# A change to a kernel

A Trainium2 kernel in raw Bass. Each change is traced through the code before it is run; then its result is given, and at the end why.

## The inputs

The reference program's inputs, by name, type and shape:

~~~text
x: float32 [4, 256, 128]
ctx_768: float32 [4, 256, 96]
mask_BxS2_bk0: bool [4, 256]
g_xattn: float32 [1]
g_ffn: float32 [1]
L0_xattn_ln_x_g: float32 [96]
L0_xattn_ln_x_b: float32 [96]
L0_xattn_ln_l_g: float32 [128]
L0_xattn_ln_l_b: float32 [128]
L0_xattn_qn_g: float32 [64]
L0_xattn_kn_g: float32 [64]
L0_xattn_Wq: float32 [128, 128]
L0_xattn_Wkv: float32 [256, 96]
L0_xattn_Wlkv: float32 [256, 128]
L0_xattn_Wo: float32 [128, 128]
L0_xattn_bo: float32 [128]
L0_ffn_expert_sel: float32 [32, 128]
L0_ffn_keys: float32 [32, 128, 64]
L0_ffn_values: float32 [32, 64, 128]
~~~

## The kernel

This version passes the check below. Parts that the changes do not touch are left out, as marked.

~~~python
from contextlib import ExitStack
import numpy as np
import concourse.bass as bass
from concourse import mybir
P = 128
ALU = mybir.AluOpType
ACT = mybir.ActivationFunctionType
F32 = mybir.dt.float32
F32R = mybir.dt.float32r
BF16 = mybir.dt.bfloat16
U8 = mybir.dt.uint8
B, S, D, DC = 4, 256, 128, 96
HEADS, DH = 2, 64
E, F = 32, 64
TOP = 4
# ... lines 16 to 22 stand in the diff
BT = S // P
KT = 2 * BT
HALF = 2
# ... lines 26 to 32 stand in the diff
LN_EPS = 1e-5
RMS_EPS = 1e-8
BIG = 2.0 ** 100
SATURATED = 16.6355323
SENTINEL = -3.0e38
TAKEN = -1.0e38
WOA = D + 1
# ... lines 40 to 62 stand in the diff
    up 0.2, up 0.3, stats_mid 3, up 0.4, low_values 0, up 0.5, low_values 1, select 2, up 0.6, low_values 2,
    up 0.7, low_values 3, norm_mid 3, up 0.8, low_values 4, up 0.9, low_values 5, turn_mid 3, up 0.10,
    low_values 6, up 0.11, low_values 7, select 3, up 0.12, up 0.13, up 0.14, up 0.15, up 1.0, up 1.1, split 1.0,
    up 1.2, split 1.1, finish 0, up 1.3, split 1.2, up 1.4, split 1.3, up 1.5, split 1.4, up 1.6, split 1.5,
    up 1.7, split 1.6, up 1.8, split 1.7, up 1.9, split 1.8, up 1.10, split 1.9, up 1.11, split 1.10, up 1.12,
# ... lines 68 to 89 stand in the diff
        at = tuple(int(i) for i in at.split("."))
        yield stage, at if len(at) > 1 else at[0]
def gated_block(nc, x_in, ctx_in, wa_in, wb_in, mask_in, keys_in, values_in, out):
    with ExitStack() as ctx:
        def sb(name, shape, dt=F32):
            return ctx.enter_context(nc.sbuf_tensor(name, shape, dt))
        def sem(name):
            return ctx.enter_context(nc.semaphore(name))
        vecs_x = sb("vecs_x", [P, VECS + NT * D])
# ... lines 99 to 105 stand in the diff
        ident = sb("ident", [P, P])
        ident_b = sb("ident_b", [P, P], BF16)
        shift_l = sb("shift_l", [SH, B, KT * P], BF16)
# ... lines 109 to 112 left out
        sel_hi, sel_lo = sb("sel_hi", [P, E], F32R), sb("sel_lo", [P, E], F32R)
# ... lines 114 to 117 left out
        var_in = sb("var_in", [P, B, KT])
        ln_in = sb("ln_in", [P, B, KT])
        rs_in = sb("rs_in", [P, B, 4, KT])
# ... lines 121 to 128 stand in the diff
        ln_qk = sb("ln_qk", [P, B, NR])
        rs_qk = sb("rs_qk", [P, B, 4, NR])
        qk = sq
        kT_hi, kT_lo = sb("kT_hi", [P, B, KT * P], F32R), sb("kT_lo", [P, B, KT * P], F32R)
        qT_hi, qT_lo = sb("qT_hi", [P, B, S], F32R), sb("qT_lo", [P, B, S], F32R)
        gq = sb("gq", [P, 1])
# ... lines 135 to 142 stand in the diff
        bn_mid = sb("bn_mid", [P, B, BT, 6])
        mv_mid = sb("mv_mid", [P, B, BT, 2])
        ln_mid = sb("ln_mid", [P, B, BT])
# ... lines 146 to 160 left out
        hid_hi, hid_lo = sb("hid_hi", [P, RING, HN], F32R), sb("hid_lo", [P, RING, HN], F32R)
        yT = xn[:, :, :].rearrange("p (h t) d -> p h (t d)", h=HALF)
# ... lines 163 to 171 stand in the diff
        in_x = [sem(f"in_x{i}") for i in range(len(LOADS))]
        in_cx = [sem(f"in_cx{i}") for i in range(len(LOADS))]
        in_wa, in_wb, in_mask = sem("in_wa"), sem("in_wb"), sem("in_mask")
        in_keys, in_values = sem("in_keys"), sem("in_values")
        out_done = sem("out_done")
        ident_zero, ident_ready, ident_b_ready = sem("ident_zero"), sem("ident_ready"), sem("ident_b_ready")
# ... lines 178 to 184 stand in the diff
        var_ready, xn_ready = sem("var_ready"), sem("xn_ready")
        ms_ready, qk_ready = sem("ms_ready"), sem("qk_ready")
        qk_lo_ready = sem("qk_lo_ready")
        max_taken, mx_ready, shift_set = sem("max_taken"), sem("mx_ready"), sem("shift_set")
        mid_ready, var_mid_ready, xm_ready, xm_lo_ready = sem("mid_ready"), sem("var_mid_ready"), sem("xm_ready"), sem("xm_lo_ready")
        logit_ready, gates_ready = sem("logit_ready"), sem("gates_ready")
        hid_ready, hid_lo_ready = sem("hid_ready"), sem("hid_lo_ready")
        res_ready = sem("res_ready")
        keys_hi_ready, values_hi_ready = sem("keys_hi_ready"), sem("values_hi_ready")
# ... lines 194 to 208 stand in the diff
            return bank[3][:, S * b:S * b + S] if b < HB else bank[3 + b][:, 0:S]
        def vec(v):
            return vecs_x[:, v:v + 1]
        block = ctx.enter_context(nc.Block())
        @block.sync
        def _(sp):
            for i, t in enumerate(LOADS):
                cols = slice(VECS + D * t.start if i else 0, VECS + D * t.stop)
                sp.dma_start(vecs_x[:, cols], x_in[:, cols]).then_inc(in_x[i], 16)
                sp.dma_start(cx[:, t, :], ctx_in[:, t, :]).then_inc(in_cx[i], 16)
# ... lines 219 to 227 stand in the diff
                for b in range(HB * h, HB * h + HB):
                    sp.wait_ge(gateT_ready, b + 1)
                    sp.dma_start(gate_rows[:, S * b:S * b + S], gateT[:, b, :]).then_inc(rows_out[h], 16)
                sp.wait_ge(rows_out[h], 16 * HB)
# ... lines 232 to 238 stand in the diff
                                 gate_rows[2 * c:2 * c + 2, HN * h:HN * (h + 1)].unsqueeze(1).to_broadcast([2, F, HN])).then_inc(gated_in[n % SLOTS], 16)
            for b in range(B):
                t = slice(BT * b, BT * b + BT)
                sp.wait_ge(res_ready, b + 1)
# ... lines 243 to 245 left out
        def _(pool):
            pool.memset(ident[:, :], 0.0).then_inc(ident_zero, 1)
            pool.wait_ge(ident_zero, 1)
# ... lines 249 to 255 stand in the diff
            pool.wait_ge(zeros_ready, 3)
            for i, row in enumerate(range(32, SH, DH)):
                pool.memset(shift_l[row:row + 1, :, S:], 0.0).then_inc(shift_rows, 1)
                pool.wait_ge(shift_rows, i + 1)
# ... lines 260 to 270 left out
        def _(dve):
# ... lines 272 to 275 left out
                dve.wait_ge(dve_step, steps[0])
            def newton(y, v, w):
# ... lines 278 to 283 stand in the diff
                for row in range(32, SH, DH):
                    dve.tensor_copy(shift_l[row:row + 1, :, 0:S], mask_b[row:row + 1, :, 0:S]).then_inc(shift_mask_ready, 1)
# ... lines 286 to 289 left out
            def low_values(q):
                part = slice(PIECE * q, PIECE * (q + 1))
                dve.wait_ge(values_hi_ready, q // 2 + 1)
                dve.tensor_tensor(v_lo[:, part], values[:, part], v_hi[:, part].bitcast(F32), ALU.subtract).then_inc(values_lo_ready, 1)
# ... lines 294 to 300 stand in the diff
                for t in range(BT):
                    dve.bn_stats(bn_in[:, b, t, :], x[:, BT * b + t, :])
                dve.wait_ge(in_cx[min(b, 2)], 16)
                for t in range(BT):
                    last = dve.bn_stats(bn_in[:, b, BT + t, :], cx[:, BT * b + t, :])
                then(last)
                for t in range(KT):
                    last = dve.bn_aggr(mv_in[:, b, t, :], bn_in[:, b, t, :])
# ... lines 309 to 312 left out
            def norm_in(b):
# ... lines 314 to 320 left out
                for t in range(BT):
                    j = BT * b + t
                    dve.tensor_scalar(cn[:, j, :], cx[:, j, :], mv_in[:, b, BT + t, 0:1],
                                      rs_in[:, b, 3, BT + t:BT + t + 1], ALU.subtract, ALU.mult).then_inc(xn_ready, 1)
                if b == 0:
# ... lines 326 to 350 stand in the diff
                for i in range(BT * HEADS):
                    n = BT * HEADS * b + i
# ... lines 353 to 360 left out
                dve.tensor_scalar(shift_c[:, b, :, 0:SH:DH], mx[:, b, :, :], -1.0, None, ALU.mult).then_inc(mx_ready, 1)
            def turn_max(b):
                dve.wait_ge(mxT_done, b + 1)
                dve.tensor_copy(shift_r[:, b, :], bank_of(b, TURN_MAX)[0:SH, :].bitcast(BF16)[:, 0:S]).then_inc(shift_set, 1)
# ... lines 365 to 371 stand in the diff
                for t in range(BT):
                    j = BT * b + t
                    last = dve.scalar_tensor_tensor(x_mid0[:, j, :], bank_of(b, OUT + t)[:, 0:D], rsum[:, j, 0:1],
                                                    x[:, j, :], ALU.mult, ALU.add)
                then(last)
                for t in range(BT):
                    j = BT * b + t
                    dve.scalar_tensor_tensor(x_mid[:, j, :], bank_of(b, OUT + t)[:, WOA:WOA + D], rsum[:, j, 1:2],
                                             x_mid0[:, j, :], ALU.mult, ALU.add).then_inc(mid_ready, 1)
            def stats_mid(b):
                dve.wait_ge(mid_ready, BT * (b + 1))
                for t in range(BT):
                    last = dve.bn_stats(bn_mid[:, b, t, :], x_mid[:, BT * b + t, :])
# ... lines 385 to 387 left out
            def norm_mid(b):
# ... lines 389 to 394 left out
                for t in range(BT):
                    j = BT * b + t
# ... lines 397 to 406 stand in the diff
                dve.tensor_tensor(xm_lo[:, b, :], bank_of(b, TURN_MID)[:, 0:S], xm_hi[:, b, :].bitcast(F32),
                                  ALU.subtract).then_inc(xm_lo_ready, 1)
            def select(b):
                t = slice(BT * b, BT * b + BT)
                tiles = range(BT * b, BT * b + BT)
# ... lines 412 to 417 left out
                for j in tiles:
                    last = dve.max(top[:, j, :], logit[:, j, 0:E])
                then(last)
                then(dve.tensor_copy(want[:, t, 0:TOP], top[:, t, 0:TOP]))
                for j in tiles:
                    last = dve.match_replace(left[:, j, :], want[:, j, :], logit[:, j, :], SENTINEL)
# ... lines 424 to 450 left out
            def finish(h):
                for b in range(HB * h, HB * h + HB):
                    t = slice(BT * b, BT * b + BT)
                    dve.wait_ge(resT_done, HB if h == 0 else b + 1)
                    dve.scalar_tensor_tensor(res[:, t, :].rearrange("p t d -> p (t d)"), turned(b),
                                             tanh_g[:, 1:2], x_mid[:, t, :].rearrange("p t d -> p (t d)"),
                                             ALU.mult, ALU.add).then_inc(res_ready, 1)
            run = {"stats_in": stats_in, "norm_in": norm_in, "sum_qk": sum_qk, "norm_qk": norm_qk,
# ... lines 459 to 465 stand in the diff
        @block.scalar
        def _(act):
# ... lines 468 to 473 left out
            def stats_in(b):
# ... lines 475 to 479 left out
                start_rsqrt(rs_in[:, b, 0, :], ln_in[:, b, :], var_in[:, b, :], y0_in)
            def turn_in(b):
# ... lines 482 to 505 stand in the diff
                act.activation(k_hi[:, QUARTER * q:QUARTER * (q + 1)], keys[:, QUARTER * q:QUARTER * (q + 1)],
                               ACT.Copy).then_inc(keys_hi_ready, 1)
            def split_values(q):
# ... lines 509 to 512 left out
            def sum_qk(b):
                act.wait_ge(ms_ready, b + 1)
                start_rsqrt(rs_qk[:, b, 0, :], ln_qk[:, b, :], ms[:, b, :], y0_qk)
            def turn_qk(b):
# ... lines 517 to 539 stand in the diff
                act.wait_ge(var_mid_ready, BT * (b + 1))
                start_rsqrt(rs_mid[:, b, 0, :], ln_mid[:, b, :], mv_mid[:, b, :, 1], y0_mid, eps[:, 0:1])
            def turn_mid(b):
                act.wait_ge(xmT_done, b + 1)
                act.activation(xm_hi[:, b, :], bank_of(b, TURN_MID)[:, 0:S], ACT.Copy).then_inc(xm_hi_ready, 1)
            def select(b):
# ... lines 546 to 550 left out
            def turn_gates(b):
                act.wait_ge(gateT_done, b + 1)
                act.activation(gateT[:, b, :], bank_of(b, TURN_GATES)[0:E, 0:S], ACT.Copy).then_inc(gateT_ready, 1)
            def split(h, c):
# ... lines 555 to 560 left out
            def finish(h):
                act.wait_ge(down_done, EC * (h + 1))
                for i in range(HB):
                    part = slice(S * i, S * i + S)
# ... lines 565 to 571 stand in the diff
                run[stage](at)
        @block.tensor
        def _(pe):
# ... lines 575 to 581 left out
            def warm(i):
# ... lines 583 to 591 stand in the diff
                pe.wait_ge(xn_ready, KT * (b + 1))
                for t in range(BT):
                    last = pe.transpose(bk[0:DC, S + P * t:S + P * t + P], cn[:, BT * b + t, :], ident[:, :])
                last.then_inc(inT_done, 1)
# ... lines 596 to 623 stand in the diff
                    n, t, a = BT * HEADS * b + i, i // HEADS, i % HEADS
                    if i < 2:
                        pe.wait_ge(qk_lo_ready, 2 * b + i + 1)
                    else:
                        pe.wait_ge(max_taken, n - 1)
                    rows = slice(DH * a, DH * a + DH)
                    pe.matmul(bank_of(b, ROW_MAX + i)[:, :], qT_hi[rows, b, P * t:P * t + P], kT_hi[rows, b, :],
                              start=True, stop=True).then_inc(max_done, 1)
            def turn_max(b):
# ... lines 633 to 635 left out
                bk = bank_of(b, TURN_MAX)[0:SH, :].bitcast(BF16)
                for t in range(BT):
                    last = pe.transpose(bk[:, P * t:P * t + P], shift_c[:, b, t, :], ident_b[:, :])
                last.then_inc(mxT_done, 1)
            def weights(b, i):
                n = HEADS * b + i
                if n == 0:
                    pe.wait_ge(shift_mask_ready, HEADS)
                    pe.wait_ge(zeros_ready, 3)
                    pe.wait_ge(shift_rows, HEADS)
                if i == 0:
                    pe.wait_ge(shift_set, b + 1)
                else:
                    pe.wait_ge(prob_ready, 2 * n)
                for t in range(2 * i, 2 * i + 2):
                    cols, keys_t = slice(S * (t % 2), S * (t % 2) + S), slice(P * t, P * t + P)
                    rows = [slice(DH * a, DH * a + DH) for a in range(HEADS)]
                    o = [head_bank(b, a)[:, cols] for a in range(HEADS)]
                    for a in range(HEADS):
                        shift = slice(DH * a, DH * a + 33)
                        pe.matmul(o[a], shift_l[shift, b, keys_t], shift_r[shift, b, :], start=True, stop=False)
                    for a in range(HEADS):
                        pe.matmul(o[a], kT_lo[rows[a], b, keys_t], qT_hi[rows[a], b, :], start=False, stop=False)
                    for a in range(HEADS):
                        pe.matmul(o[a], kT_hi[rows[a], b, keys_t], qT_lo[rows[a], b, :], start=False, stop=False)
                    for a in range(HEADS):
# ... lines 662 to 685 stand in the diff
                    pe.wait_ge(xm_ready, j + 1)
                    last = pe.transpose(bank_of(b, TURN_MID)[:, P * t:P * t + P], xm[:, j, :], ident[:, :])
                last.then_inc(xmT_done, 1)
            def select(b):
# ... lines 690 to 693 left out
                for t in range(BT):
                    tt = slice(P * t, P * t + P)
                    last = product(bank_of(b, SELECT)[:, E * t:E * t + E], (xm_hi[:, b, tt], xm_lo[:, b, tt]),
                                   (sel_hi[:, :], sel_lo[:, :]), True, True)
                last.then_inc(logit_done, 1)
            def turn_gates(b):
# ... lines 700 to 721 left out
            def down(h, c):
# ... lines 723 to 726 left out
                if n < WHOLE:
                    pe.wait_ge(hid_ready, n + 1)
                    last = pe.matmul(bank[ACC_BANK[h]][:, :], values[:, cc], hid[:, n % 3, :],
                                     start=(c == 0), stop=(c == EC - 1))
                else:
# ... lines 732 to 736 left out
                    last = product(bank[ACC_BANK[h]][:, :], (v_hi[:, cc], v_lo[:, cc]),
                                   (hid_hi[:, m % RING, :], hid_lo[:, m % RING, :]), c == 0, c == EC - 1)
                last.then_inc(down_done, 1)
            def finish(h):
                for b in range(HB * h, HB * h + HB):
                    pe.wait_ge(yT_ready, HB if h == 0 else b + 1)
                    for t in range(BT):
                        col = S * (b % HB) + P * t
# ... lines 745 to 751 stand in the diff
                run[stage](at)
def kernel(**inputs):
# ... lines 754 to 757 left out
    def tiles(t):
# ... lines 759 to 764 left out
    for h in range(HEADS):
        vecs[DH * h:DH * h + DH, V_QG] = a["L0_xattn_qn_g"]
        vecs[DH * h:DH * h + DH, V_KG] = a["L0_xattn_kn_g"]
# ... lines 768 to 782 stand in the diff
        "wa_in": wa,
        "wb_in": wb,
# ... lines 785 to 794 left out
~~~

## The check

Each version is built for the chip and then run in the instruction-level simulator with its race detector on. The run must end, and the outputs must be finite and agree with the reference within bounds. A version can fail by a data race, a semaphore race, a deadlock, NaN or inf, wrong values, a read of memory that it has not written, or a refusal by the build. The simulator fills memory that was never written with NaN and refuses most reads of bytes that still belong to an earlier tile.

## Change 1, to the kernel above

~~~diff
--- before.py
+++ after.py
@@ -16,7 +16,7 @@
 SH = 97
 EC = E * F // P
 QUARTER = EC * P // 4
-WARM_UP = 2
+WARM_UP = 1
 RING = 4
 WHOLE = 16
 NT = B * S // P
@@ -26,7 +26,6 @@
 HB = B // HALF
 HT = NT // HALF
 HN = HT * P
-G = 6
 SLOTS = 6
 PIECE = EC * P // 8
 NR = KT * HEADS + BT * HEADS
@@ -40,23 +39,23 @@
 PE_ORDER = """
     warm 0, warm 1, warm 2, warm 3, warm 4, warm 5, warm 6, warm 7, warm 8, warm 9, warm 10, warm 11, warm 12,
     warm 13, warm 14, warm 15, warm 16, warm 17, warm 18, warm 19, warm 20, warm 21, warm 22, warm 23, turn_in 0,
-    project 0, turn_in 1, project 1, turn_qk 0, turn_in 2, row_max 0, project 2, turn_max 0, turn_qk 1,
-    weights 0.0, turn_in 3, weights 0.1, turn_qk 2, row_max 1, project 3, row_max 2, turn_max 1, attend 0.0,
-    attend 0.1, weights 1.0, turn_max 2, out_proj 0, turn_qk 3, weights 1.1, weights 2.0, attend 1.0, attend 1.1,
-    row_max 3, out_proj 1, turn_max 3, turn_mid 0, weights 2.1, weights 3.0, turn_mid 1, select 0, attend 2.0,
-    attend 2.1, select 1, out_proj 2, weights 3.1, turn_gates 0, turn_gates 1, attend 3.0, attend 3.1, up 0.0,
-    turn_mid 2, out_proj 3, up 0.1, up 0.2, up 0.3, down 0.0, up 0.4, down 0.1, up 0.5, select 2, down 0.2,
-    up 0.6, down 0.3, up 0.7, down 0.4, up 0.8, down 0.5, turn_mid 3, up 0.9, down 0.6, up 0.10, down 0.7,
-    up 0.11, turn_gates 2, select 3, down 0.8, up 0.12, down 0.9, up 0.13, down 0.10, up 0.14, down 0.11,
-    turn_gates 3, up 0.15, down 0.12, up 1.0, down 0.13, down 0.14, up 1.1, down 0.15, up 1.2, up 1.3, finish 0,
-    down 1.0, up 1.4, down 1.1, up 1.5, up 1.6, down 1.2, up 1.7, down 1.3, up 1.8, down 1.4, up 1.9, down 1.5,
-    up 1.10, down 1.6, up 1.11, up 1.12, down 1.7, up 1.13, down 1.8, up 1.14, down 1.9, up 1.15, down 1.10,
-    down 1.11, down 1.12, down 1.13, down 1.14, down 1.15, finish 1
+    project 0, fold 0, turn_in 1, project 1, vlat 0, vctx 0, vlat 1, vctx 1, turn_qk 0, turn_in 2, row_max 0,
+    vlat 2, vctx 2, project 2, turn_max 0, turn_qk 1, weights 0.0, turn_in 3, weights 0.1, turn_qk 2, row_max 1,
+    vlat 3, vctx 3, project 3, row_max 2, turn_max 1, attend 0.0, attend 0.1, weights 1.0, turn_max 2, turn_qk 3,
+    weights 1.1, weights 2.0, attend 1.0, attend 1.1, row_max 3, turn_max 3, turn_mid 0, weights 2.1,
+    weights 3.0, turn_mid 1, select 0, attend 2.0, attend 2.1, select 1, weights 3.1, turn_gates 0, turn_gates 1,
+    attend 3.0, attend 3.1, up 0.0, turn_mid 2, up 0.1, up 0.2, up 0.3, down 0.0, up 0.4, down 0.1, up 0.5,
+    select 2, down 0.2, up 0.6, down 0.3, up 0.7, down 0.4, up 0.8, down 0.5, turn_mid 3, up 0.9, down 0.6,
+    up 0.10, down 0.7, up 0.11, turn_gates 2, select 3, down 0.8, up 0.12, down 0.9, up 0.13, down 0.10, up 0.14,
+    down 0.11, turn_gates 3, up 0.15, down 0.12, up 1.0, down 0.13, down 0.14, up 1.1, down 0.15, up 1.2, up 1.3,
+    finish 0, down 1.0, up 1.4, down 1.1, up 1.5, up 1.6, down 1.2, up 1.7, down 1.3, up 1.8, down 1.4, up 1.9,
+    down 1.5, up 1.10, down 1.6, up 1.11, up 1.12, down 1.7, up 1.13, down 1.8, up 1.14, down 1.9, up 1.15,
+    down 1.10, down 1.11, down 1.12, down 1.13, down 1.14, down 1.15, finish 1
 """
 DVE_ORDER = """
-    stats_in 0, norm_in 0, stats_in 1, norm_in 1, stats_in 2, sum_qk 0, norm_in 2, norm_qk 0, sum_qk 1,
-    turn_qk 0, shift_mask 0, row_max 0, norm_qk 1, stats_in 3, turn_max 0, norm_in 3, sum_qk 2, turn_qk 1,
-    norm_qk 2, row_max 1, turn_qk 2, row_max 2, turn_max 1, scale_wo 0, sum_qk 3, norm_qk 3, turn_max 2,
+    ones_row 0, stats_in 0, norm_in 0, scale_wo 0, stats_in 1, norm_in 1, stats_in 2, sum_qk 0, norm_in 2,
+    norm_qk 0, sum_qk 1, turn_qk 0, shift_mask 0, row_max 0, norm_qk 1, stats_in 3, turn_max 0, norm_in 3,
+    sum_qk 2, turn_qk 1, norm_qk 2, row_max 1, turn_qk 2, row_max 2, turn_max 1, sum_qk 3, norm_qk 3, turn_max 2,
     out_proj 0, stats_mid 0, norm_mid 0, turn_qk 3, row_max 3, out_proj 1, stats_mid 1, turn_max 3, turn_mid 0,
     norm_mid 1, turn_mid 1, low_keys 0, low_keys 1, low_keys 2, low_keys 3, low_keys 4, low_keys 5, low_keys 6,
     low_keys 7, select 0, select 1, out_proj 2, stats_mid 2, norm_mid 2, up 0.0, out_proj 3, up 0.1, turn_mid 2,
@@ -68,22 +67,25 @@
     split 1.11, up 1.13, split 1.12, up 1.14, split 1.13, up 1.15, split 1.14, split 1.15, finish 1
 """
 ACT_ORDER = """
-    stats_in 0, turn_in 0, stats_in 1, project 0, stats_in 2, turn_in 1, sum_qk 0, project 1, turn_qk 0,
-    turn_in 2, split_keys 0, sum_qk 1, split_keys 1, project 2, stats_in 3, split_keys 2, weights 0.0, turn_qk 1,
-    sum_qk 2, turn_in 3, split_keys 3, weights 0.1, turn_qk 2, project 3, attend 0.0, attend 0.1, sum_qk 3,
-    weights 1.0, turn_qk 3, stats_mid 0, weights 1.1, weights 2.0, attend 1.0, attend 1.1, stats_mid 1,
-    turn_mid 0, weights 2.1, weights 3.0, turn_mid 1, select 0, attend 2.0, attend 2.1, select 1, weights 3.1,
-    turn_gates 0, turn_gates 1, stats_mid 2, attend 3.0, attend 3.1, turn_mid 2, split_values 0, split_values 1,
-    split_values 2, split_values 3, stats_mid 3, select 2, turn_mid 3, turn_gates 2, select 3, turn_gates 3,
-    split 1.0, finish 0, split 1.1, split 1.2, split 1.3, split 1.4, split 1.5, split 1.6, split 1.7, split 1.8,
-    split 1.9, split 1.10, split 1.11, split 1.12, split 1.13, split 1.14, split 1.15, finish 1
+    stats_in 0, turn_in 0, fold 0, stats_in 1, project 0, stats_in 2, turn_in 1, sum_qk 0, project 1, vlat 0,
+    vctx 0, vlat 1, vctx 1, turn_qk 0, turn_in 2, split_keys 0, sum_qk 1, split_keys 1, vlat 2, vctx 2,
+    project 2, stats_in 3, split_keys 2, weights 0.0, turn_qk 1, sum_qk 2, turn_in 3, split_keys 3, weights 0.1,
+    turn_qk 2, vlat 3, vctx 3, project 3, sum_qk 3, weights 1.0, turn_qk 3, stats_mid 0, weights 1.1,
+    weights 2.0, stats_mid 1, turn_mid 0, weights 2.1, weights 3.0, turn_mid 1, select 0, select 1, weights 3.1,
+    turn_gates 0, turn_gates 1, stats_mid 2, turn_mid 2, split_values 0, split_values 1, split_values 2,
+    split_values 3, stats_mid 3, select 2, turn_mid 3, turn_gates 2, select 3, turn_gates 3, split 1.0, finish 0,
+    split 1.1, split 1.2, split 1.3, split 1.4, split 1.5, split 1.6, split 1.7, split 1.8, split 1.9,
+    split 1.10, split 1.11, split 1.12, split 1.13, split 1.14, split 1.15, finish 1
 """
-A_LAT, A_CTX = 0, G * DH
-A_COLS = A_CTX + 4 * DH
+A_LAT, A_CTX = 0, 4 * DH
+A_SEL = A_CTX + HEADS * DH
+A_COLS = A_SEL + E
 V_LG, V_LB, V_CG, V_CB, V_QG, V_KG, V_GX, V_GF = range(8)
 VECS = 8
-B_WO, B_SEL = 0, HEADS * WOA
-B_COLS = B_SEL + E
+B_LV, B_CV = 0, HEADS * D
+B_WO = B_CV + HEADS * (DC + 1)
+B_ONE = B_WO + HEADS * D
+B_COLS = B_ONE + P
 def stages(order):
     for entry in order.split(","):
         stage, at = entry.split()
@@ -99,7 +101,8 @@
         x = vecs_x[:, VECS:].rearrange("p (t d) -> p t d", t=NT)
         cx = sb("cx", [P, NT, DC])
         wa = sb("wa", [P, A_COLS])
-        wb = sb("wb", [P, B_COLS])
+        wb = sb("wb", [DH + 1, B_COLS])
+        folded = sb("folded", [P, 2 * HEADS * D])
         mask_u8 = sb("mask_u8", [P, B, S], U8)
         keys = sb("keys", [P, EC * P])
         values = sb("values", [P, EC * P])
@@ -121,8 +124,8 @@
         xn = sb("xn", [P, NT, D])
         cn = cx
         inT = sb("inT", [P, SLOTS // 2, B, S])
-        xnT, cnT = inT[:, 0, :, :], inT[0:DC, 1, :, :]
-        proj = sb("proj", [P, B, KT, G, DH + 1])
+        xnT, cnT = inT[:, 0, :, :], inT[0:DC + 1, 1, :, :]
+        vw = sb("vw", [P, B, KT, HEADS, WOA])
         sq = sb("sq", [P, B, NR, DH])
         ss = sb("ss", [P, B, NR])
         ms = sb("ms", [P, B, NR])
@@ -135,8 +138,7 @@
         junk = sb("junk", [P, 2, KT * P], BF16)
         mx = sb("mx", [P, B, BT, HEADS])
         shift_c = sb("shift_c", [P, B, BT, SH], BF16)
-        prob = sb("prob", [P, 2, KT, S])
-        oT = sb("oT", [DH + 1, 2, HEADS, S])
+        prob = sb("prob", [P, 2, HEADS, KT, S])
         rsum = sb("rsum", [P, NT, HEADS])
         x_mid0 = sb("x_mid0", [P, NT, D])
         x_mid = sb("x_mid", [P, NT, D])
@@ -163,9 +165,11 @@
         res = x_mid0
         bank = [ctx.enter_context(nc.psum_tensor(f"bank{i}", [P, 512], F32)) for i in range(8)]
         H_BANK, ACC_BANK = (0, 1, 2), (3, 7)
-        TURN_IN, PROJECT, TURN_QK, ROW_MAX, TURN_MAX, UNITS, OUT, TURN_MID, SELECT, TURN_GATES = 0, 1, 4, 6, 10, 11, 17, 19, 20, 21
+        TURN_IN, PROJECT, TURN_QK, ROW_MAX, TURN_MAX, OUT, TURN_MID, SELECT, TURN_GATES = 0, 1, 4, 7, 10, 17, 19, 20, 21
         def bank_of(b, use):
             return bank[2 * b + use % 2]
+        def value_bank(b, kind):
+            return bank[6 + kind] if b < HB else bank_of(b, 1 - kind)
         def head_bank(b, a):
             return bank[2 * b + a]
         LOADS = (slice(0, BT), slice(BT, 2 * BT), slice(2 * BT, NT))
@@ -178,7 +182,7 @@
         ones_ready, zeros_ready, shift_ready = sem("ones_ready"), sem("zeros_ready"), sem("shift_ready")
         sentinels_ready = sem("sentinels_ready")
         keys_lo_ready, values_lo_ready = sem("keys_lo_ready"), sem("values_lo_ready")
-        shift_rows, eps_ready = sem("shift_rows"), sem("eps_ready")
+        row_ready, shift_rows, eps_ready = sem("row_ready"), sem("shift_rows"), sem("eps_ready")
         mask_ready, shift_mask_ready, wo_ready = sem("mask_ready"), sem("shift_mask_ready"), sem("wo_ready")
         dve_step = sem("dve_step")
         gq_ready, sel_ready = sem("gq_ready"), sem("sel_ready")
@@ -194,15 +198,17 @@
         squares_ready, hid_hi_ready = sem("squares_ready"), sem("hid_hi_ready")
         tanh_ready, act_step = sem("tanh_ready"), sem("act_step")
         y0_in, y0_qk, y0_mid = sem("y0_in"), sem("y0_qk"), sem("y0_mid")
-        inT_ready, proj_ready, qk_hi_ready = sem("inT_ready"), sem("proj_ready"), sem("qk_hi_ready")
-        prob_ready, oT_ready = sem("prob_ready"), sem("oT_ready")
+        inT_ready, qk_hi_ready = sem("inT_ready"), sem("qk_hi_ready")
+        fold_ready, vlat_ready, vctx_ready = sem("fold_ready"), sem("vlat_ready"), sem("vctx_ready")
+        prob_ready = sem("prob_ready")
         xm_hi_ready, exp_ready, gateT_ready = sem("xm_hi_ready"), sem("exp_ready"), sem("gateT_ready")
         yT_ready = sem("yT_ready")
         rows_out = [sem(f"rows_out{h}") for h in range(HALF)]
         gated_in = [sem(f"gated_in{i}") for i in range(SLOTS)]
         inT_done, proj_done, qkT_done = sem("inT_done"), sem("proj_done"), sem("qkT_done")
         max_done, mxT_done, score_done = sem("max_done"), sem("mxT_done"), sem("score_done")
-        attend_done, out_done_pe, xmT_done = sem("attend_done"), sem("out_done_pe"), sem("xmT_done")
+        fold_done, vlat_done, vctx_done = sem("fold_done"), sem("vlat_done"), sem("vctx_done")
+        attend_done, xmT_done = sem("attend_done"), sem("xmT_done")
         logit_done, gateT_done = sem("logit_done"), sem("gateT_done")
         up_done, down_done, resT_done = sem("up_done"), sem("down_done"), sem("resT_done")
         def turned(b):
@@ -219,9 +225,9 @@
                 if i == 0:
                     sp.dma_start(wa[:, :], wa_in).then_inc(in_wa, 16)
                 if i == 1:
+                    sp.dma_start(wb[:, :], wb_in).then_inc(in_wb, 16)
                     sp.dma_start(mask_u8[:, :, :].rearrange("p b s -> p (b s)"),
                                  mask_in.to_broadcast([P, B * S])).then_inc(in_mask, 16)
-            sp.dma_start(wb[:, :], wb_in).then_inc(in_wb, 16)
             sp.dma_start(keys[:, :], keys_in).then_inc(in_keys, 16)
             sp.dma_start(values[:, :], values_in).then_inc(in_values, 16)
             for h in range(HALF):
@@ -232,7 +238,9 @@
                 for c in range(EC):
                     n = EC * h + c
                     if n == 0:
-                        sp.wait_ge(proj_done, 3 * B)
+                        sp.wait_ge(proj_done, 2 * B)
+                        sp.wait_ge(vlat_done, B)
+                        sp.wait_ge(vctx_done, B)
                     if n >= SLOTS:
                         sp.wait_ge(hid_ready, n - SLOTS + 1)
                     sp.dma_start(gated[:, n % SLOTS, :],
@@ -249,7 +257,7 @@
             pool.affine_select(out=ident[:, :], in_=ident[:, :], compare_op=ALU.not_equal, fill=1.0, base=0,
                                pattern=[[-1, P]], channel_multiplier=1).then_inc(ident_ready, 1)
             for b in range(B):
-                pool.memset(proj[:, b, :, G - HEADS:G, DH:DH + 1], 1.0).then_inc(ones_ready, 1)
+                pool.memset(vw[:, b, :, :, D:D + 1], 1.0).then_inc(ones_ready, 1)
             pool.memset(shift_l[:, :, :], 1.0).then_inc(zeros_ready, 1)
             pool.memset(mask_b[:, :, S:], 0.0).then_inc(zeros_ready, 1)
             pool.memset(shift_c[:, :, :, :], 0.0).then_inc(zeros_ready, 1)
@@ -278,6 +286,8 @@
                 then(dve.scalar_tensor_tensor(w[:, 1, :], y, -0.5, y, ALU.mult, ALU.mult))
                 then(dve.tensor_tensor(w[:, 2, :], w[:, 1, :], v, ALU.mult))
                 then(dve.scalar_tensor_tensor(w[:, 3, :], w[:, 2, :], 1.5, y, ALU.add, ALU.mult))
+            def ones_row(i):
+                dve.memset(cnT[DC:DC + 1, :, :], 1.0).then_inc(row_ready, 1)
             def shift_mask():
                 dve.wait_ge(mask_ready, 1)
                 dve.wait_ge(zeros_ready, 3)
@@ -294,7 +304,7 @@
             def scale_wo():
                 dve.wait_ge(in_wb, 16)
                 dve.wait_ge(tanh_ready, 1)
-                wo = wb[0:DH + 1, B_WO:B_WO + HEADS * WOA].rearrange("p (a n) -> p a n", a=HEADS)[:, :, 0:D]
+                wo = wb[:, B_WO:B_WO + HEADS * D]
                 dve.tensor_scalar(wo, wo, tanh_g[0:DH + 1, 0:1], None, ALU.mult).then_inc(wo_ready, 1)
             def stats_in(b):
                 dve.wait_ge(in_x[min(b, 2)], 16)
@@ -326,25 +336,24 @@
                     dve.tensor_scalar(gq[:, :], vec(V_QG), float(DH) ** -0.5, None, ALU.mult).then_inc(gq_ready, 1)
                     dve.wait_ge(gq_ready, 1)
             def sum_qk(b):
-                dve.wait_ge(squares_ready, 3 * (b + 1))
+                dve.wait_ge(squares_ready, 2 * (b + 1))
                 then(dve.tensor_reduce(ss[:, b, :], sq[:, b, :, :], mybir.AxisListType.X, ALU.add))
                 dve.tensor_scalar(ms[:, b, :], ss[:, b, :], 1.0 / DH, RMS_EPS * RMS_EPS, ALU.mult, ALU.max).then_inc(ms_ready, 1)
             def norm_qk(b):
                 dve.wait_ge(ms_ready, b + 1)
                 dve.wait_ge(y0_qk, b + 1)
                 newton(rs_qk[:, b, 0, :], ms[:, b, :], rs_qk[:, b, :, :])
-                for lo, hi, src, n in ((0, KT * HEADS, proj[:, b, :, 2:4, 0:DH], KT),
-                                       (KT * HEADS, NR, proj[:, b, BT:, 0:2, 0:DH], BT)):
-                    scale = rs_qk[:, b, 3, lo:hi].rearrange("p (t a) -> p t a", t=n).unsqueeze(3)
-                    dve.tensor_tensor(qk[:, b, lo:hi, :].rearrange("p (t a) d -> p t a d", t=n), src,
-                                      scale.to_broadcast([P, n, HEADS, DH]), ALU.mult).then_inc(qk_ready, 1)
+                for lo, hi, src in ((0, KT * HEADS, bank_of(b, PROJECT)[:, :]), (KT * HEADS, NR, bank_of(b, PROJECT + 1)[:, 0:S])):
+                    dve.tensor_tensor(qk[:, b, lo:hi, :], src.rearrange("p (r d) -> p r d", d=DH),
+                                      rs_qk[:, b, 3, lo:hi].unsqueeze(2).to_broadcast([P, hi - lo, DH]),
+                                      ALU.mult).then_inc(qk_ready, 1)
             def turn_qk(b):
                 dve.wait_ge(qk_hi_ready, 2 * b + 1)
+                dve.scalar_tensor_tensor(qT_lo[:, b, :], bank_of(b, TURN_QK + 1)[:, 0:S], gq[:, :],
+                                         qT_hi[:, b, :].bitcast(F32), ALU.mult, ALU.subtract).then_inc(qk_lo_ready, 1)
+                dve.wait_ge(qk_hi_ready, 2 * b + 2)
                 dve.scalar_tensor_tensor(kT_lo[:, b, :], bank_of(b, TURN_QK)[:, :], vec(V_KG),
                                          kT_hi[:, b, :].bitcast(F32), ALU.mult, ALU.subtract).then_inc(qk_lo_ready, 1)
-                dve.wait_ge(qk_hi_ready, 2 * b + 2)
-                dve.scalar_tensor_tensor(qT_lo[:, b, :], bank_of(b, TURN_QK + 1)[:, 0:S], gq[:, :],
-                                         qT_hi[:, b, :].bitcast(F32), ALU.mult, ALU.subtract).then_inc(qk_lo_ready, 1)
             def row_max(b):
                 if b == 0:
                     dve.wait_ge(mask_ready, 1)
@@ -365,7 +374,7 @@
             def out_proj(b):
                 for t in range(BT):
                     j = BT * b + t
-                    dve.wait_ge(out_done_pe, j + 1)
+                    dve.wait_ge(attend_done, j + 1)
                     last = dve.reciprocal(rsum[:, j, :],
                                           bank_of(b, OUT + t)[:, 0:2 * WOA].rearrange("p (a n) -> p a n", a=HEADS)[:, :, D])
                 then(last)
@@ -397,10 +406,10 @@
                     dve.tensor_scalar(xm[:, j, :], x_mid[:, j, :], mv_mid[:, b, t, 0:1],
                                       rs_mid[:, b, 3, t:t + 1], ALU.subtract, ALU.mult).then_inc(xm_ready, 1)
                 if b == 0:
-                    dve.wait_ge(in_wb, 16)
-                    dve.tensor_copy(sel_hi[:, :], wb[:, B_SEL:B_SEL + E]).then_inc(sel_ready, 1)
+                    dve.wait_ge(in_wa, 16)
+                    dve.tensor_copy(sel_hi[:, :], wa[:, A_SEL:A_SEL + E]).then_inc(sel_ready, 1)
                     dve.wait_ge(sel_ready, 1)
-                    dve.tensor_tensor(sel_lo[:, :], wb[:, B_SEL:B_SEL + E], sel_hi[:, :].bitcast(F32),
+                    dve.tensor_tensor(sel_lo[:, :], wa[:, A_SEL:A_SEL + E], sel_hi[:, :].bitcast(F32),
                                       ALU.subtract).then_inc(sel_ready, 1)
             def turn_mid(b):
                 dve.wait_ge(xm_hi_ready, b + 1)
@@ -459,7 +468,7 @@
                    "turn_qk": turn_qk, "stats_mid": stats_mid, "row_max": row_max, "turn_max": turn_max, "split": lambda at: split(*at),
                    "out_proj": out_proj, "norm_mid": norm_mid, "turn_mid": turn_mid, "select": select,
                    "low_keys": low_keys, "low_values": low_values,
-                   "shift_mask": lambda at: shift_mask(),
+                   "ones_row": ones_row, "shift_mask": lambda at: shift_mask(),
                    "scale_wo": lambda at: scale_wo(), "up": lambda at: up(*at), "finish": finish}
             for stage, at in stages(DVE_ORDER):
                 run[stage](at)
@@ -482,24 +491,26 @@
                 bk = bank_of(b, TURN_IN)
                 act.wait_ge(inT_done, b + 1)
                 act.activation(xnT[:, b, :], bk[:, 0:S], ACT.Identity, bias=vec(V_LB), scale=vec(V_LG)).then_inc(inT_ready, 1)
-                act.activation(cnT[:, b, :], bk[0:DC, S:2 * S], ACT.Identity, bias=vec(V_CB)[0:DC], scale=vec(V_CG)[0:DC]).then_inc(inT_ready, 1)
+                act.activation(cnT[0:DC, b, :], bk[0:DC, S:2 * S], ACT.Identity, bias=vec(V_CB)[0:DC], scale=vec(V_CG)[0:DC]).then_inc(inT_ready, 1)
             def project(b):
-                for i in range(3):
-                    n = 3 * b + i
-                    bk = bank_of(b, PROJECT + i)
-                    act.wait_ge(proj_done, n + 1)
-                    if i < BT:
-                        src = bk[:, 0:G * DH].rearrange("p (g d) -> p g d", g=G)
-                        dst = proj[:, b, BT + i, :, 0:DH]
-                        act.activation(sq[:, b, HEADS * (BT + i):HEADS * (BT + i + 1), :], src[:, 2:4, :], ACT.Square)
-                        act.activation(sq[:, b, HEADS * (KT + i):HEADS * (KT + i + 1), :], src[:, 0:2, :],
-                                       ACT.Square).then_inc(squares_ready, 1)
-                    else:
-                        src = bk[:, :].rearrange("p (t g d) -> p t g d", t=BT, g=4)
-                        dst = proj[:, b, 0:BT, 2:G, 0:DH]
-                        act.activation(sq[:, b, 0:HEADS * BT, :].rearrange("p (t a) d -> p t a d", t=BT), src[:, :, 0:2, :],
-                                       ACT.Square).then_inc(squares_ready, 1)
-                    act.activation(dst, src, ACT.Copy).then_inc(proj_ready, 1)
+                act.wait_ge(proj_done, 2 * b + 1)
+                act.activation(sq[:, b, 0:KT * HEADS, :].rearrange("p r d -> p (r d)"), bank_of(b, PROJECT)[:, :],
+                               ACT.Square).then_inc(squares_ready, 1)
+                act.wait_ge(proj_done, 2 * b + 2)
+                act.activation(sq[:, b, KT * HEADS:NR, :].rearrange("p r d -> p (r d)"), bank_of(b, PROJECT + 1)[:, 0:S],
+                               ACT.Square).then_inc(squares_ready, 1)
+            def fold(i):
+                act.wait_ge(fold_done, 1)
+                act.activation(folded[:, 0:HEADS * D], bank[7][:, 0:HEADS * D], ACT.Copy).then_inc(fold_ready, 1)
+                act.activation(folded[0:DC + 1, HEADS * D:], bank[7][0:DC + 1, HEADS * D:], ACT.Copy).then_inc(fold_ready, 1)
+            def vlat(b):
+                act.wait_ge(vlat_done, b + 1)
+                act.activation(vw[:, b, BT:, :, 0:D], value_bank(b, 0)[:, :].rearrange("p (t a d) -> p t a d", t=BT, a=HEADS),
+                               ACT.Copy).then_inc(vlat_ready, 1)
+            def vctx(b):
+                act.wait_ge(vctx_done, b + 1)
+                act.activation(vw[:, b, 0:BT, :, 0:D], value_bank(b, 1)[:, :].rearrange("p (t a d) -> p t a d", t=BT, a=HEADS),
+                               ACT.Copy).then_inc(vctx_ready, 1)
             def split_keys(q):
                 if q == 0:
                     act.wait_ge(in_keys, 16)
@@ -517,23 +528,17 @@
                 if b == 0:
                     act.wait_ge(gq_ready, 1)
                 act.wait_ge(qkT_done, 2 * b + 1)
+                act.activation(qT_hi[:, b, :], bank_of(b, TURN_QK + 1)[:, 0:S], ACT.Copy, scale=gq[:, :]).then_inc(qk_hi_ready, 1)
+                act.wait_ge(qkT_done, 2 * b + 2)
                 act.activation(kT_hi[:, b, :], bank_of(b, TURN_QK)[:, :], ACT.Copy, scale=vec(V_KG)).then_inc(qk_hi_ready, 1)
-                act.wait_ge(qkT_done, 2 * b + 2)
-                act.activation(qT_hi[:, b, :], bank_of(b, TURN_QK + 1)[:, 0:S], ACT.Copy, scale=gq[:, :]).then_inc(qk_hi_ready, 1)
             def weights(b, i):
                 for a in range(HEADS):
                     act.wait_ge(score_done, HEADS * (2 * b + i) + a + 1)
-                    if b >= 1 and i == 0:
-                        act.wait_ge(attend_done, HEADS * (b - 1) + a + 1)
-                    act.activation(prob[:, a, 2 * i:2 * i + 2, :],
+                    if b >= 2 and i == 0 and a == 0:
+                        act.wait_ge(attend_done, BT * (b - 1))
+                    act.activation(prob[:, b % 2, a, 2 * i:2 * i + 2, :],
                                    head_bank(b, a)[:, :].rearrange("p (t s) -> p t s", t=2),
                                    ACT.Exp).then_inc(prob_ready, 1)
-            def attend(b, a):
-                n = HEADS * b + a
-                act.wait_ge(attend_done, n + 1)
-                if b >= 2:
-                    act.wait_ge(out_done_pe, BT * (b - 1))
-                act.activation(oT[:, b % 2, a, :], head_bank(b, a)[0:DH + 1, 0:S], ACT.Copy).then_inc(oT_ready, 1)
             def stats_mid(b):
                 if b == 0:
                     act.wait_ge(eps_ready, 1)
@@ -565,7 +570,7 @@
                     act.activation(yT[:, h, part], bank[ACC_BANK[h]][:, part], ACT.Copy).then_inc(yT_ready, 1)
             run = {"stats_in": stats_in, "turn_in": turn_in, "project": project, "sum_qk": sum_qk, "turn_qk": turn_qk,
                    "split_keys": split_keys, "split_values": split_values, "split": lambda at: split(*at),
-                   "weights": lambda at: weights(*at), "attend": lambda at: attend(*at), "stats_mid": stats_mid,
+                   "weights": lambda at: weights(*at), "fold": fold, "vlat": vlat, "vctx": vctx, "stats_mid": stats_mid,
                    "turn_mid": turn_mid, "select": select, "turn_gates": turn_gates,
                    "finish": finish}
             for stage, at in stages(ACT_ORDER):
@@ -583,9 +588,11 @@
                 if i == 0:
                     pe.wait_ge(ident_ready, 1)
                 for _ in range(WARM_UP):
-                    pe.matmul(bank[7][:, 0:P], ident[:, :], ident[:, :], start=True, stop=True)
+                    pe.matmul(bank[5][:, 0:P], ident[:, :], ident[:, :], start=True, stop=True)
             def turn_in(b):
                 bk = bank_of(b, TURN_IN)
+                if b == 3:
+                    pe.wait_ge(vlat_ready, HB)
                 pe.wait_ge(xn_ready, KT * b + BT)
                 for t in range(BT):
                     pe.transpose(bk[:, P * t:P * t + P], xn[:, BT * b + t, :], ident[:, :])
@@ -596,28 +603,68 @@
             def project(b):
                 if b == 0:
                     pe.wait_ge(in_wa, 16)
-                for i in range(3):
-                    if i < 2:
-                        pe.wait_ge(inT_ready, 2 * b + i + 1)
-                    bk = bank_of(b, PROJECT + i)
-                    if i == 2:
-                        pe.wait_ge(proj_ready, 3 * b + 1)
-                    if i < BT:
-                        last = pe.matmul(bk[:, 0:G * DH], xnT[:, b, P * i:P * i + P], wa[:, A_LAT:A_LAT + G * DH],
-                                         start=True, stop=True)
-                    else:
-                        for t in range(BT):
-                            last = pe.matmul(bk[:, 4 * DH * t:4 * DH * (t + 1)], cnT[:, b, P * t:P * t + P],
-                                             wa[0:DC, A_CTX:A_CTX + 4 * DH], start=True, stop=True)
-                    last.then_inc(proj_done, 1)
+                pe.wait_ge(inT_ready, 2 * b + 1)
+                if b >= HB:
+                    pe.wait_ge(vlat_ready, b + 1)
+                for t in range(BT):
+                    last = pe.matmul(bank_of(b, PROJECT)[:, 4 * DH * t:4 * DH * (t + 1)], xnT[:, b, P * t:P * t + P],
+                                     wa[:, A_LAT:A_CTX], start=True, stop=True)
+                last.then_inc(proj_done, 1)
+                pe.wait_ge(inT_ready, 2 * b + 2)
+                if b >= HB:
+                    pe.wait_ge(vctx_ready, b + 1)
+                for t in range(BT):
+                    last = pe.matmul(bank_of(b, PROJECT + 1)[:, P * t:P * t + P], cnT[0:DC, b, P * t:P * t + P],
+                                     wa[0:DC, A_CTX:A_SEL], start=True, stop=True)
+                last.then_inc(proj_done, 1)
+            def fold(i):
+                pe.wait_ge(wo_ready, 1)
+                for a in range(HEADS):
+                    wo = wb[:, B_WO + D * a:B_WO + D * a + D]
+                    pe.matmul(bank[7][:, D * a:D * a + D], wb[:, B_LV + D * a:B_LV + D * a + D], wo, start=True, stop=True)
+                    last = pe.matmul(bank[7][0:DC + 1, D * (HEADS + a):D * (HEADS + a) + D],
+                                     wb[:, B_CV + (DC + 1) * a:B_CV + (DC + 1) * (a + 1)], wo, start=True, stop=True)
+                last.then_inc(fold_done, 1)
+            def vlat(b):
+                pe.wait_ge(fold_ready, 2)
+                pe.wait_ge(inT_ready, 2 * b + 1)
+                if b == 1:
+                    pe.wait_ge(vlat_ready, 1)
+                if b == 3:
+                    pe.wait_ge(vctx_ready, HB)
+                bk = value_bank(b, 0)
+                for t in range(BT):
+                    lat = xnT[:, b, P * t:P * t + P]
+                    for a in range(HEADS):
+                        o = bk[:, D * (HEADS * t + a):D * (HEADS * t + a) + D]
+                        last = pe.matmul(o, lat, folded[:, D * a:D * a + D], start=True, stop=(a > 0))
+                        if a == 0:
+                            pe.matmul(o, wb[:, B_ONE:B_ONE + P], wb[:, B_WO:B_WO + D], start=False, stop=True)
+                last.then_inc(vlat_done, 1)
+            def vctx(b):
+                if b == 0:
+                    pe.wait_ge(row_ready, 1)
+                if b == 1:
+                    pe.wait_ge(vctx_ready, 1)
+                pe.wait_ge(fold_ready, 2)
+                pe.wait_ge(inT_ready, 2 * b + 2)
+                bk = value_bank(b, 1)
+                for t in range(BT):
+                    last = pe.matmul(bk[:, HEADS * D * t:HEADS * D * (t + 1)], cnT[:, b, P * t:P * t + P],
+                                     folded[0:DC + 1, HEADS * D:], start=True, stop=True)
+                last.then_inc(vctx_done, 1)
             def turn_qk(b):
-                pe.wait_ge(proj_ready, 3 * (b + 1))
-                for kind, tiles, first in ((0, KT, 0), (1, BT, KT)):
-                    pe.wait_ge(qk_ready, 2 * b + kind + 1)
-                    for t in range(tiles):
-                        src = qk[:, b, HEADS * (first + t):HEADS * (first + t + 1), :].rearrange("p a d -> p (a d)")
-                        last = pe.transpose(bank_of(b, TURN_QK + kind)[:, P * t:P * t + P], src, ident[:, :])
-                    last.then_inc(qkT_done, 1)
+                pe.wait_ge(qk_ready, 2 * b + 1)
+                for t in range(BT):
+                    src = qk[:, b, 4 * t:4 * t + HEADS, :].rearrange("p a d -> p (a d)")
+                    last = pe.transpose(bank_of(b, TURN_QK + 1)[:, P * t:P * t + P], src, ident[:, :])
+                last.then_inc(qkT_done, 1)
+                pe.wait_ge(qk_ready, 2 * b + 2)
+                for t in range(KT):
+                    first = KT * HEADS + HEADS * t if t < BT else 4 * (t - BT) + HEADS
+                    src = qk[:, b, first:first + HEADS, :].rearrange("p a d -> p (a d)")
+                    last = pe.transpose(bank_of(b, TURN_QK)[:, P * t:P * t + P], src, ident[:, :])
+                last.then_inc(qkT_done, 1)
             def row_max(b):
                 pe.wait_ge(qk_hi_ready, 2 * (b + 1))
                 for i in range(BT * HEADS):
@@ -662,24 +709,17 @@
                         last = pe.matmul(o[a], kT_hi[rows[a], b, keys_t], qT_hi[rows[a], b, :], start=False, stop=True)
                         if t == 2 * i + 1:
                             last.then_inc(score_done, 1)
-            def attend(b, a):
-                n = HEADS * b + a
-                if n == 0:
+            def attend(b, t):
+                if b == 0:
                     pe.wait_ge(ones_ready, B)
-                pe.wait_ge(prob_ready, 2 * HEADS * b + HEADS + a + 1)
-                for t in range(KT):
-                    last = pe.matmul(head_bank(b, a)[0:DH + 1, 0:S], proj[:, b, t, 4 + a, :], prob[:, a, t, :],
-                                     start=(t == 0), stop=(t == KT - 1))
+                pe.wait_ge(vlat_ready, b + 1)
+                pe.wait_ge(vctx_ready, b + 1)
+                pe.wait_ge(prob_ready, 2 * HEADS * (b + 1))
+                for a in range(HEADS):
+                    for j in range(KT):
+                        last = pe.matmul(bank_of(b, OUT + t)[:, WOA * a:WOA * a + WOA], prob[:, b % 2, a, j, P * t:P * t + P],
+                                         vw[:, b, j, a, :], start=(j == 0), stop=(j == KT - 1))
                 last.then_inc(attend_done, 1)
-            def out_proj(b):
-                if b == 0:
-                    pe.wait_ge(wo_ready, 1)
-                pe.wait_ge(oT_ready, HEADS * (b + 1))
-                for t in range(BT):
-                    for a in range(HEADS):
-                        last = pe.matmul(bank_of(b, OUT + t)[:, WOA * a:WOA * a + WOA], oT[:, b % 2, a, P * t:P * t + P],
-                                         wb[0:DH + 1, B_WO + WOA * a:B_WO + WOA * a + WOA], start=True, stop=True)
-                    last.then_inc(out_done_pe, 1)
             def turn_mid(b):
                 for t in range(BT):
                     j = BT * b + t
@@ -745,7 +785,7 @@
                         last = pe.transpose(turned(b)[:, P * t:P * t + P], yT[:, h, col:col + P], ident[:, :])
                     last.then_inc(resT_done, 1)
             run = {"warm": warm, "turn_in": turn_in, "project": project, "turn_qk": turn_qk, "row_max": row_max, "turn_max": turn_max,
-                   "weights": lambda at: weights(*at), "attend": lambda at: attend(*at), "out_proj": out_proj,
+                   "weights": lambda at: weights(*at), "fold": fold, "vlat": vlat, "vctx": vctx, "attend": lambda at: attend(*at),
                    "turn_mid": turn_mid, "select": select, "turn_gates": turn_gates,
                    "up": lambda at: up(*at), "down": lambda at: down(*at), "finish": finish}
             for stage, at in stages(PE_ORDER):
@@ -768,15 +808,19 @@
     vecs[:, V_GX] = a["g_xattn"]
     vecs[:, V_GF] = a["g_ffn"]
     wa = np.zeros((P, A_COLS), f32)
-    wa[:, 0:P] = a["L0_xattn_Wq"].T
-    wa[:, P:A_CTX] = a["L0_xattn_Wlkv"].T
-    wa[0:DC, A_CTX:A_COLS] = a["L0_xattn_Wkv"].T
-    wb = np.zeros((P, B_COLS), f32)
+    wa[:, A_LAT:A_LAT + P] = a["L0_xattn_Wq"].T
+    wa[:, A_LAT + P:A_CTX] = a["L0_xattn_Wlkv"][0:P].T
+    wa[0:DC, A_CTX:A_SEL] = a["L0_xattn_Wkv"][0:P].T
+    wa[:, A_SEL:A_COLS] = a["L0_ffn_expert_sel"].T
+    wb = np.zeros((DH + 1, B_COLS), f32)
     for h in range(HEADS):
-        wb[0:DH, WOA * h:WOA * h + D] = a["L0_xattn_Wo"][:, DH * h:DH * h + DH].T
-        wb[DH, WOA * h + D] = 1.0
-    wb[:, B_SEL:B_SEL + E] = a["L0_ffn_expert_sel"].T
-    wb[DH, 0:D] = a["L0_xattn_bo"]
+        rows = slice(P + DH * h, P + DH * h + DH)
+        wb[0:DH, B_LV + D * h:B_LV + D * h + D] = a["L0_xattn_Wlkv"][rows]
+        wb[0:DH, B_CV + (DC + 1) * h:B_CV + (DC + 1) * h + DC] = a["L0_xattn_Wkv"][rows]
+        wb[0:DH, B_WO + D * h:B_WO + D * h + D] = a["L0_xattn_Wo"][:, DH * h:DH * h + DH].T
+    wb[DH, B_CV + DC] = 1.0
+    wb[DH, B_WO:B_WO + D] = a["L0_xattn_bo"]
+    wb[DH, B_ONE:B_COLS] = 1.0
     arrays = {
         "x_in": np.concatenate([vecs, tiles(a["x"]).reshape(P, NT * D)], axis=1),
         "ctx_in": tiles(a["ctx_768"]),
~~~

### Trace

1. Hunks in order.
 - Constants: `WARM_UP` 2→1, `G` dropped. New stage strings add `fold`, `vlat`, `vctx`, `ones_row`; `out_proj` leaves PE and `attend` leaves ACT. New column maps for `wa`, `wb`.
 - Buffers: `wb` becomes [65, 834], `folded` [P, 512] is new, `cnT` gains row 96, `proj`→`vw` [P,4,4,2,129], `prob` gains a parity dim, `oT` goes.
 - PSUM: `ROW_MAX` 6→7, `UNITS` goes, `value_bank` arrives.
 - Semaphores: `row_ready`, `fold_*`, `vlat_*`, `vctx_*` are added; `proj_ready`, `oT_ready`, `out_done_pe` go.
 - SP: `wb` loads earlier; the first `gated` load has three waits. Pool: ones go to `vw`.
 - DVE: `ones_row`, `scale_wo`, `sum_qk`, `norm_qk`, `turn_qk`, `out_proj`, `sel` source.
 - ACT: `turn_in`, `project`, `fold`, `vlat`, `vctx`, `turn_qk`, `weights`.
 - PE: warm bank, `turn_in`, `project`, `fold`, `vlat`, `vctx`, `turn_qk`, `attend`. Host: array layout.

2. Space and shapes. Bytes per partition: proj 24960 → vw 16512; prob 8192 → 16384; oT −4096; wb 1288 → 3336; folded +2048; wa 2560 → 1664 (416 columns). The total falls by about 1.2 KiB.

3. Algebra of the fold. `wb[:, B_LV + D*a...]` is [65,128] with row 64 zero, so `bank[7]` columns 128a hold Wv_a^T·Wo_a^T·tanh. The context part has lhsT [65,97]; only head 0 has `wb[DH, B_CV + DC] = 1.0`, so output row 96 is bo·tanh for a=0 and 0 for a=1. `cnT` row 96 is 1, so head 0's context values carry bo. The latent values get it from `wb[:, B_ONE:B_ONE + P]` (row 64 ones) times head 0's `wo`. Head 0's prob-weighted sum divided by its denominator therefore adds bo once. `vw[..., D:D+1] = 1.0` gives the denominator at index 128, where `out_proj` takes its reciprocal. Values agree.

4. Do accumulation bits break in `vlat`? For each (t,a=0) the pair start=True/stop=False, start=False/stop=True is issued with no other start between; a=1 opens afterwards. The Trainium skill's PSUM page says a first matmul clears the bank's bits, not its data, so finished columns survive. `attend` finishes a=0's four matmuls before a=1 starts. `fold` holds only single-matmul groups. Closed.

5. Bank use, early batches. `bank_of(b, use)` is 2b + use%2. turn_in: 2b. project: latent 2b+1, then context 2b. The latent matmul waits `inT_ready` 2b+1 while ACT may still read bank 2b, a different bank; the context matmul waits 2b+2, after both reads of 2b. fold uses bank 7, vlat 0/1 bank 6, vctx 0/1 bank 7. vctx 0 overwrites the fold result: `pe.wait_ge(fold_ready, 2)` covers both copies. vlat 1 waits `vlat_ready` 1, vctx 1 waits `vctx_ready` 1.

6. Late batches. b=2: turn_in bank 4, vlat bank 5, vctx bank 4 after `inT_ready` 6, project on 5 after `vlat_ready` 3 and on 4 after `vctx_ready` 3. b=3: turn_in bank 6 waits `vlat_ready` HB=2; vlat 3 on bank 7 waits `vctx_ready` 2; vctx 3 on bank 6 waits `inT_ready` 8; project 3 waits 4 and 4. Warm-up moved to bank 5, which only PE touches until vlat 2. Every handover has a wait.

7. q/k path without `proj`. Squares of bank 2b+1 fill sq rows 0:8 (q0,q1,k0,k1 per tile) and bank 2b fills 8:12. `sum_qk` waits 2(b+1) squares. norm_qk reads the same banks into `qk` with the same row order. May PE overwrite bank 2b+1 early? `turn_qk` waits `qk_ready` 2b+1, incremented after DVE's read; ACT's square reads precede it through `squares_ready`, `ms_ready`. q sources are rows 4t:4t+2. Key sources are 8+2t for context, then 4(t−2)+2 for latent: 8, 10, 2, 6. Correct, and context comes first as in `vw`. Bank 2b is written only after `qk_ready` 2b+2.

8. Swapped order of q and k. PE's first `qkT_done` is q; ACT copies q first from TURN_QK+1 and DVE takes `qT_lo` at `qk_hi_ready` 2b+1. With `ROW_MAX` 7, i=0 uses bank 2b+1 after `qk_lo_ready` 2b+1 (q read), i=1 bank 2b after 2b+2 (k read). But i=0 reads only hi parts, already waited by `qk_hi_ready` 2(b+1). i=2 reuses 2b+1 after `max_taken` 4b+1. DVE's `row_max` read lines are left out.

9. prob and attend. `weights` ACT increments `prob_ready` four per b; PE's second half waits 4b+2, `attend` 4(b+1). attend writes banks 2b+1 and 2b, whose Exp reads that count covers. Slot reuse: b=2 waits `attend_done` 2, b=3 waits 4; attend increments two per b, in order, and TensorE matmuls complete in program order by the skill. `out_proj` waits j+1 and reads the bank whose group has ended while PE writes the other. Closed.

10. `inT` and new row 96. `ones_row` writes cnT[96:97], a start at a quadrant boundary; ACT writes only `cnT[0:DC]`; PE waits `row_ready` before vctx 0. The printed wait for the first gated load grows to `proj_done` 8, `vlat_done` 4, `vctx_done` 4, which are all readers of xnT and cnT. Row 96's memset precedes through `row_ready`. `folded[97:, 256:]` is never written, and vctx reads only `0:DC + 1`.

11. wb readers. PE waits `wo_ready`, set by DVE after `in_wb` and the in-place scale, so LV, CV and ONE columns have landed too. `sel` now waits `in_wa`, matching `wa[:, A_SEL:...]` filled by expert_sel.T. One open place: `tanh_ready`'s increment is left out, and `scale_wo` now precedes ACT's `fold 0`. The printed ACT stages before it do not show it; its definition lies in omitted lines, so nothing is concluded from it.

12. Deadlock walk. ACT turn_in 0 → PE project 0 → fold 0 needs DVE scale_wo after norm_in 0, which needs ACT stats_in 0: met. DVE sum_qk 0 needs ACT project 0, which follows fold 0 and stats_in 1 (DVE stats_in 1 comes earlier): met. ACT vlat 2 needs PE row_max 0, which needs DVE turn_qk 0 and row_max 0, needing ACT turn_qk 0, earlier: met. ACT project 2 → stats_in 3: DVE norm_qk 1 needs ACT sum_qk 1, earlier. ACT weights 0.0 needs DVE turn_max 0 just after stats_in 3: met. ACT vlat 3 needs PE row_max 1, needing DVE turn_qk 1, norm_qk 2 (sum_qk 2 earlier on ACT), row_max 1: met. ACT sum_qk 3 needs DVE row_max 2 and turn_max 1; PE row_max 2 follows project 3, whose vlat/vctx copies precede on ACT.

13. Late walk. ACT stats_mid 1 needs DVE row_max 3 and out_proj 1; PE attends 1.x after weights 1.1, before row_max 3: met. weights 3.0 on ACT needs `shift_set` 4 from DVE turn_max 3 after stats_mid 1, and `attend_done` 4: met. ACT select 1 before weights 3.1 matches PE select 1, weights 3.1; attend 2.x needs `prob_ready` 12, reached at weights 2.1. No cycle appears.

14. Engine rules and semaphores. norm_qk's tensor_tensor has one PSUM input. ACT and DVE outputs to the new buffers are SBUF. Every new semaphore has a single incrementing engine. The removed `proj_ready` waits are replaced by `qk_ready`, `vlat_ready` and `vctx_ready`; `oT_ready` had only the removed consumer in printed lines.

15. No fault was found. The riskiest new access is vlat 3 into bank 7, last read by ACT's vctx 1, closed by `pe.wait_ge(vctx_ready, HB)`. Residual risk lies in the omitted tanh placement and in rounding near the top-4 selection after the folded product. The forecast is a pass.

Verdict before the run: it passes the check (chance of passing: 86 in 100).

### Result

The version passed the check.

## Why change 1 passed

A near version failed with a data race:

~~~text
RaceCondition: Serialization hazard (Pool instruction with Q7 core 6 writing SBUF partitions 96-111 then Pool instruction with Q7 core 0 writing SBUF partitions 96-111): the earlier instruction is Pool instruction #11 and engine Pool is only synchronized with Pool instructions through #5 when the current instruction issues; two Q7 cores both reading, or both writing, the same 16 SBUF partitions at the same time can corrupt data and hang the Pool engine (seen on trn2 hardware). Make the Pool engine wait for the earlier instruction's completion before it issues the current one.
Earlier instruction:
[cut]
~~~

From that version to this one (the hunks that bear on the fault; 2 others are left out):

~~~diff
--- before.py
+++ after.py
@@ -54,7 +54,7 @@
 """
 DVE_ORDER = """
-    stats_in 0, norm_in 0, scale_wo 0, stats_in 1, norm_in 1, stats_in 2, sum_qk 0, norm_in 2, norm_qk 0,
-    sum_qk 1, turn_qk 0, shift_mask 0, row_max 0, norm_qk 1, stats_in 3, turn_max 0, norm_in 3, sum_qk 2,
-    turn_qk 1, norm_qk 2, row_max 1, turn_qk 2, row_max 2, turn_max 1, sum_qk 3, norm_qk 3, turn_max 2,
+    ones_row 0, stats_in 0, norm_in 0, scale_wo 0, stats_in 1, norm_in 1, stats_in 2, sum_qk 0, norm_in 2,
+    norm_qk 0, sum_qk 1, turn_qk 0, shift_mask 0, row_max 0, norm_qk 1, stats_in 3, turn_max 0, norm_in 3,
+    sum_qk 2, turn_qk 1, norm_qk 2, row_max 1, turn_qk 2, row_max 2, turn_max 1, sum_qk 3, norm_qk 3, turn_max 2,
     out_proj 0, stats_mid 0, norm_mid 0, turn_qk 3, row_max 3, out_proj 1, stats_mid 1, turn_max 3, turn_mid 0,
     norm_mid 1, turn_mid 1, low_keys 0, low_keys 1, low_keys 2, low_keys 3, low_keys 4, low_keys 5, low_keys 6,
@@ -183,5 +183,5 @@
         sentinels_ready = sem("sentinels_ready")
         keys_lo_ready, values_lo_ready = sem("keys_lo_ready"), sem("values_lo_ready")
-        shift_rows, eps_ready = sem("shift_rows"), sem("eps_ready")
+        row_ready, shift_rows, eps_ready = sem("row_ready"), sem("shift_rows"), sem("eps_ready")
         mask_ready, shift_mask_ready, wo_ready = sem("mask_ready"), sem("shift_mask_ready"), sem("wo_ready")
         dve_step = sem("dve_step")
@@ -259,5 +259,4 @@
             for b in range(B):
                 pool.memset(vw[:, b, :, :, D:D + 1], 1.0).then_inc(ones_ready, 1)
-            pool.memset(cnT[DC:DC + 1, :, :], 1.0).then_inc(ones_ready, 1)
             pool.memset(shift_l[:, :, :], 1.0).then_inc(zeros_ready, 1)
             pool.memset(mask_b[:, :, S:], 0.0).then_inc(zeros_ready, 1)
@@ -288,4 +287,6 @@
                 then(dve.tensor_tensor(w[:, 2, :], w[:, 1, :], v, ALU.mult))
                 then(dve.scalar_tensor_tensor(w[:, 3, :], w[:, 2, :], 1.5, y, ALU.add, ALU.mult))
+            def ones_row(i):
+                dve.memset(cnT[DC:DC + 1, :, :], 1.0).then_inc(row_ready, 1)
             def shift_mask():
                 dve.wait_ge(mask_ready, 1)
@@ -468,5 +469,5 @@
                    "out_proj": out_proj, "norm_mid": norm_mid, "turn_mid": turn_mid, "select": select,
                    "low_keys": low_keys, "low_values": low_values,
-                   "shift_mask": lambda at: shift_mask(),
+                   "ones_row": ones_row, "shift_mask": lambda at: shift_mask(),
                    "scale_wo": lambda at: scale_wo(), "up": lambda at: up(*at), "finish": finish}
             for stage, at in stages(DVE_ORDER):
@@ -643,5 +644,5 @@
             def vctx(b):
                 if b == 0:
-                    pe.wait_ge(ones_ready, B + 1)
+                    pe.wait_ge(row_ready, 1)
                 if b == 1:
                     pe.wait_ge(vctx_ready, 1)
~~~

The risky spot is row 96 of `cnT`, the constant one that carries the output bias into `vctx`. It is a one-partition write starting at partition 96. The passing version gives it to VectorE: `dve.memset(cnT[DC:DC + 1, :, :], 1.0).then_inc(row_ready, 1)`, and `pe.wait_ge(row_ready, 1)` holds the first `vctx`.

The near version wrote the row on Pool, directly after the memsets of `vw[:, b, :, :, D:D + 1]`, with no wait between. A memset starting at partition 0 gives partitions 96-111 to core 6; one starting at 96 gives them to core 0. The message reports exactly that pair of cores, with Pool synchronized only through #5 when #11 must have finished. The pair is likely the last `vw` memset and the `cnT` memset; the message does not name them. The deciding rule, from the message, is that Pool must wait for the earlier instruction before another core writes the same 16 partitions. The GPSIMD page agrees that consecutive Pool instructions are no barrier between cores.

The kept Pool write of `shift_l` row 96 has the same shape, but `pool.wait_ge(zeros_ready, 3)` and `pool.wait_ge(shift_rows, i + 1)` stand in front of it or between its rows. A Pool wait before the `cnT` memset was not run.

On a chip. No chip run of this version is shown, and a pass in the simulator leaves that open.

The trace in hindsight. The forecast was right. Steps 5, 6 and 12 decided it by closing bank handovers and stage order; step 10 closed the order from `row_ready` to `vctx` and the reuse of `inT` by the gated loads, but never asked why VectorE rather than Pool writes the row.

Step 2 is false at "wb 1288 → 3336": the old width is 2·129 + 32 = 290 columns, 1160 bytes. Hence "falls by about 1.2 KiB" is false too: −8448 + 8192 − 4096 + 2176 + 2048 − 896 = −1024 bytes, 1 KiB.

Step 11 left the `tanh_ready` increment open, in left-out lines, and step 8 the `row_max` reads; the pass settles both for the simulator. It also settles the rounding doubt of step 15 for the check's inputs.

To carry over. When a change adds a constant row that starts at a nonzero partition, check which engine writes it: on Pool the Q7 cores count from the operand's start, so it needs a wait or an explicit drain after earlier Pool writes to those 16 partitions by another core.
